# Row attention with residual, layer norm and a top-2 mixture of experts

A Trainium2 kernel in raw Bass, and a series of changes to it. Each change is traced through the code, then its result is given.

The kernel cuts 2304 tokens into eight chunks of 288 and runs them through a software pipeline in which PE, ACT, DVE and Pool execute the same `steps`, from -3 to 8, on different chunks. PE projects, scores and attends through fixed PSUM banks, ACT evacuates some of the banks and computes exponentials and rstd values, and DVE does softmax, residual, top-2 routing and slot positions. Pool scatters each token's normed row, id and gate twice, once per chosen expert, into `slots` with indirect DMAs, and a second loop runs `NT` expert tiles over those slots. Buffers such as `qs`, `km` and `rows` alternate by chunk parity. All order between engines comes from counting semaphores, with waits on chunk number plus one and a credit where a buffer starts free.

## The inputs

The reference program's inputs, by name, type and shape:

~~~text
x: float32 [4, 128, 24, 24]
L0_conv_w_qkv: float32 [384, 128]
L0_conv_w_out: float32 [128, 128]
L0_conv_b_out: float32 [128]
L0_ffn_W_gate: float32 [128, 16]
L0_ffn_W1: float32 [16, 128, 256]
L0_ffn_W2: float32 [16, 256, 128]
~~~

## The kernel

This version passes the check below. Parts that the changes do not touch are left out, as marked.

~~~python
from contextlib import ExitStack
import numpy as np
import concourse.bass as bass
from concourse import mybir
F32 = mybir.dt.float32
BF16 = mybir.dt.bfloat16
I32 = mybir.dt.int32
U32 = mybir.dt.uint32
ALU = mybir.AluOpType
ACT = mybir.ActivationFunctionType
AX = mybir.AxisListType
P = 128
B, C, H, W = 4, 128, 24, 24
HEADS = 8
HD = C // HEADS
SCALE = HD ** -0.5
E = 16
HID = 256
NHALF = HID // P
EPS_C = 1e-6
EPS_T = 1e-5
TOK = B * H * W
RG = 4
WP = 32
GT = RG * W
NG = 3
CT = NG * GT
CR = NG * RG
NCH = TOK // CT
HF = 2
HQ = HEADS // HF
NP = HEADS // 2
TOPK = 2
TS = 128
CAP = TOK + TS
RW = C + 4
ID, GATE = C, C + 1
NT = (TOPK * TOK + E * (TS - 1)) // TS + 1
XB = 8
WB = 4
HEAD = NT % XB
LOOPS = NT // XB - 1
YROWS = TOPK * TOK
WARM = 6
KEEP = 2
IN_RANGE = "clamped where the tile table is worked out"
SKIP = 8192
def build(nc, x, w_qkv, w_out, b_out, w_gate, w1, w2, out):
    x_v = x.rearrange("b c h w -> c b (h w)")
    out_v = out.rearrange("b c h w -> c b (h w)")
    slots = nc.dram_tensor("slots", (E * CAP, RW), F32, kind="Internal").ap()
    y_rows = nc.dram_tensor("y_rows", (YROWS, C), F32, kind="Internal").ap()
    ctx = ExitStack()
    with ctx:
        def sb(name, shape, dt=F32):
            return ctx.enter_context(nc.sbuf_tensor(name, shape, dt))
        def sem(name):
            return ctx.enter_context(nc.semaphore(name))
        x_sb = sb("x_sb", [P, TOK])
        t_sb = sb("t_sb", [P, TOK])
        wqkv_sb = sb("wqkv_sb", [P, 3, C])
        wout_sb = sb("wout_sb", [P, C])
        wT = sb("wT", [P, 4, C])
        bo = sb("bo", [P, 1])
        wg = sb("wg", [P, E])
        w_sb = sb("w_sb", [P, E, HID + NHALF * C])
        id_wg = sb("id_wg", [P, P + E])
        ident, wgc = id_wg[:, 0:P], id_wg[:, P:]
        cmat = sb("cmat", [P, P])
        avg = sb("avg", [P, P])
# ... lines 71 to 153 left out
        NY = TOK // P
        FB = 4
        YB = [(m, min(m + FB, NY)) for m in range(0, NY, FB)]
# ... lines 157 to 159 left out
        ps = ctx.enter_context(nc.psum_tensor("ps", [P, 8 * 512], F32))
        def bank(i, n=512, p=P):
            return ps[0:p, i * 512:i * 512 + n]
        XC_Q, VAR_K, S0, AV0, V_B, PJ_B, TR_B, POS_B = 0, 1, 2, 4, 4, 5, 6, 7
        TL = ps[0:GT, TR_B * 512:TR_B * 512 + NG * (C + E)]
        POS = ps[0:GT, POS_B * 512:POS_B * 512 + NG * E]
        CNT = ps[0:P, POS_B * 512 + 64:POS_B * 512 + 64 + E]
        TAB = ps[0:P, POS_B * 512 + 128:POS_B * 512 + 128 + 3 * NT]
# ... lines 168 to 195 left out
        s_e = sem("s_e")
        s_et = sem("s_et")
        s_av = sem("s_av")
        s_av0 = sem("s_av0")
        s_o = sem("s_o")
        s_pj = sem("s_pj")
        s_t = sem("s_t")
        s_tcp = sem("s_tcp")
        s_lg = sem("s_lg")
        s_tl = sem("s_tl")
        s_st = sem("s_st")
        s_rows = sem("s_rows")
        s_m0 = sem("s_m0")
        s_mt = sem("s_mt")
        s_gx = sem("s_gx")
        s_pos = sem("s_pos")
        s_pb = sem("s_pb")
        s_macc = sem("s_macc")
        s_meta = sem("s_meta")
        s_scat = [sem(f"s_scat{i}") for i in range(2)]
        s_cnt = sem("s_cnt")
        s_facts = sem("s_facts")
        s_tabp = sem("s_tabp")
        s_tab = sem("s_tab")
        s_ld = [sem(f"s_ld{i}") for i in range(XB)]
# ... lines 221 to 238 left out
        NCST = 12
        CREDIT = 1
        TPI = 2
        def has(k):
            return not isinstance(k, int) or 0 <= k < NCH
        def steps(eng, step):
            for n in range(-3, 1):
                step(n, n % 2)
            with eng.Fori(0, (NCH - 4) // 2) as i:
                for j in (1, 2):
                    step(i * 2 + j, j % 2)
            for n in range(NCH - 3, NCH + 1):
                step(n, n % 2)
        def tiles(eng, step, last=NT):
            for j in range(HEAD):
                step(0, j)
            with eng.Fori(0, LOOPS) as i:
                for j in range(HEAD, HEAD + XB):
                    step(i, j)
            for t in range(HEAD + LOOPS * XB, last):
                step(0, t)
        def used(i, j):
            return i * 16 + 16 * (j // XB + 1)
        block = ctx.enter_context(nc.Block())
        @block.sync
        def _(sp):
            sp.dma_start(x_sb[:, 0:TOK // B], x_v[:, 0, :]).then_inc(s_xin[0], 16)
            sp.dma_start(wqkv_sb[:, :, :], w_qkv.rearrange("(a o) c -> o a c", a=3)).then_inc(s_win, 16)
            sp.dma_start(x_sb[:, TOK // B:].rearrange("c (b n) -> c b n", b=B - 1),
                         x_v[:, 1:, :]).then_inc(s_xin[1], 16)
            sp.wait_ge(s_cstv, 2)
            sp.dma_start(slots.rearrange("(e p) w -> p e w", e=E)[0:TS, :, :],
                         pad_rows[:, :].unsqueeze(1).broadcast_to([P, E, RW])).then_inc(s_pre, 16)
            sp.wait_ge(s_xin[1], 16)
            sp.dma_start(w_sb[:, :, 0:HID], w1.rearrange("e d h -> d e h")).then_inc(s_wl, 16)
            for f in range(NHALF):
                sp.dma_start(w_sb[:, :, HID + f * C:HID + (f + 1) * C],
                             w2[:, f * P:(f + 1) * P, :].rearrange("e p d -> p e d")).then_inc(s_wl, 16)
            sp.sem_inc(s_free, TPI)
            with sp.Fori(0, NCH // TPI) as i:
                for c in range(TPI):
                    sp.wait_ge(s_scat[c], i * (16 * TOPK * NG) + 16 * TOPK * NG)
                    sp.sem_inc(s_free, 1)
            sp.wait_ge(s_tab, 1)
            sp.wait_ge(s_pre, 16)
            sp.wait_ge(s_scat[0], 16 * TOPK * NG * NCH // 2)
            sp.wait_ge(s_scat[1], 16 * TOPK * NG * NCH // 2)
            def load(off, i, j):
                sp.dma_start(xs[j % XB][:, :], slots[bass.DynSlice(off, TS), :]).then_inc(s_ld[j % XB], 16)
            def offsets(t, n):
                return nc.values_load_multi_w_load_instructions(
                    rowoff[0:1, bass.ds(t, n)], engines=(sp.engine,), min_val=0, max_val=E * CAP - TS,
                    skip_runtime_bounds_check_because=IN_RANGE)[1]
            for j0 in range(0, XB, 4):
                for j, off in enumerate(offsets(j0, 4)):
                    load(off, 0, j0 + j)
            def reload(i, j, off):
                t = i * XB + j
                sp.wait_ge(s_trx, t + 1)
                sp.wait_ge(s_ret, t + 1)
                load(off, i, j)
            for j, off in enumerate(offsets(XB, HEAD)):
                reload(0, j, off)
            with sp.Fori(0, LOOPS) as i:
                for j, off in enumerate(offsets(i * XB + HEAD + XB, XB)):
                    reload(i, HEAD + j, off)
            for b in range(XB):
                sp.wait_ge(s_ysc[b], 16 * len(range(b, NT, XB)))
            y_v = y_rows.rearrange("(k n p) d -> p k n d", k=TOPK, p=P)
            for b, (n0, n1) in enumerate(YB):
                for k in range(TOPK):
                    sp.dma_start(yk[:, k, n0 * C:n1 * C].rearrange("p (n d) -> p n d", d=C),
                                 y_v[:, k, n0:n1, :]).then_inc(s_yk[b], 16)
            for b in range(B):
                sp.wait_ge(s_fin, -(-(b + 1) * (TOK // B) // (FB * P)))
                sp.dma_start(out_v[:, b, :], fin[:, b * (TOK // B):(b + 1) * (TOK // B)]).then_inc(s_out, 16)
            sp.wait_ge(s_out, 16 * B)
        @block.gpsimd
        def _(pool):
            g = nc.gpsimd
            for free in (s_ids, s_tcp):
                pool.sem_inc(free, CREDIT)
            g.memset(chunk_step[:, :, :], float(CT))
            g.memset(ident[:, :], 0.0).then_inc(s_cst, 1)
            g.memset(tri[:, :], 0.0).then_inc(s_cst, 1)
            g.memset(hmask[:, :], 1.0).then_inc(s_cst, 1)
            pool.wait_ge(s_cst, 3)
            g.affine_select(out=ident[:, :], in_=ident[:, :], compare_op=ALU.not_equal, fill=1.0,
                            base=0, pattern=[[-1, P]], channel_multiplier=1).then_inc(s_cst, 1)
            g.affine_select(out=tri[:, :], in_=tri[:, :], compare_op=ALU.is_ge, fill=1.0,
                            base=0, pattern=[[-1, GT]], channel_multiplier=1).then_inc(s_cst, 1)
            g.affine_select(out=hmask[:, :], in_=hmask[:, :], compare_op=ALU.is_ge, fill=0.0,
                            base=0, pattern=[[-HD, HEADS]], channel_multiplier=1).then_inc(s_cst, 1)
            pool.wait_ge(s_cst, 6)
            g.affine_select(out=hmask[:, :], in_=hmask[:, :], compare_op=ALU.is_ge, fill=0.0,
                            base=HD - 1, pattern=[[HD, HEADS]], channel_multiplier=-1).then_inc(s_cst, 1)
            exact = dict(allow_small_or_imprecise_dtypes=True)
            g.iota(iota_e[:, :], pattern=[[1, E]], base=0, channel_multiplier=0, **exact).then_inc(s_cst, 1)
            g.iota(ebase[:, :], pattern=[[CAP, E]], base=0, channel_multiplier=0, **exact).then_inc(s_cst, 1)
            g.iota(ids[:, :, :], pattern=[[TOK, TOPK], [GT, NG]], base=0, channel_multiplier=1,
                   **exact).then_inc(s_cst, 1)
            g.iota(iota_s[:, :], pattern=[[0, 1]], base=0, channel_multiplier=TS, **exact).then_inc(s_cst, 1)
            g.iota(iota_p[:, :], pattern=[[0, 1]], base=0, channel_multiplier=1, **exact).then_inc(s_cst, 1)
            pool.wait_ge(s_pre, 16)
            def step(n, c):
                if has(n):
                    pool.wait_ge(s_t, n + 1)
                    pool.sem_inc(s_carrier, 1)
                    g.tensor_copy(t_sb[:, bass.ds(n * CT, CT)], tc[c][:, :]).then_inc(s_tcp, 1)
                m, o = n - 1, 1 - c
                if has(m):
                    pool.wait_ge(s_meta, m + 1)
                    pool.sem_inc(s_carrier, 1)
                    for k in range(TOPK):
                        for gr in range(NG):
                            g.indirect_dma_start(
                                out=slots[:, :],
                                out_offset=bass.IndirectOffsetOnAxis(
                                    ap=dest[o][:, k * NG + gr:k * NG + gr + 1], axis=0),
                                in_=rows[o][:, k, gr, :], in_offset=None).then_inc(s_scat[o], 16)
                    g.tensor_tensor(ids[:, :, :], ids[:, :, :], chunk_step[:, :, :], ALU.add).then_inc(s_ids, 1)
            steps(pool, step)
            def scatter_outputs(i, j):
                b = j % XB
                pool.wait_ge(s_y, i * XB + j + 1)
                pool.sem_inc(s_carrier, 1)
                g.indirect_dma_start(
                    out=y_rows[:, :], out_offset=bass.IndirectOffsetOnAxis(ap=ret[b][:, 0:1], axis=0),
                    in_=y_sb[b][:, :], in_offset=None,
                    bounds_check=YROWS - 1, oob_is_err=False).then_inc(s_ysc[b], 16)
            tiles(pool, scatter_outputs)
        @block.scalar
        def _(act):
            a = nc.scalar
            act.dma_start(wout_sb[:, :], w_out).then_inc(s_win, 16)
            act.dma_start(wg[:, :], w_gate).then_inc(s_win, 16)
            act.dma_start(bo[:, :], b_out.rearrange("(c a) -> c a", a=1)).then_inc(s_win, 16)
            act.preload_act_table_set("natural_log_exp_and_others")
            act.wait_ge(s_cst, NCST)
            def turned_weights():
                act.wait_ge(s_wtp, 1)
                a.activation(wT[:, :, :], bank(S0).rearrange("p (a c) -> p a c", a=4), ACT.Copy).then_inc(s_wt, 1)
                act.wait_ge(s_wtp, 2)
                a.activation(wgc[:, :], bank(S0 + 1, E), ACT.Copy).then_inc(s_wt, 1)
            def squares(k, c):
                act.wait_ge(s_xc, k + 1)
                a.activation(sq[c][:, :], bank(XC_Q, CT), ACT.Square).then_inc(s_sq, 1)
            def channel_rstd(k):
                act.wait_ge(s_var, k + 1)
                if not isinstance(k, int) or k > 0:
                    act.wait_ge(s_xn, k)
                a.activation(lnv[:, :], bank(VAR_K, CT), ACT.Ln, bias=eps_c[:, 0:1]).then_inc(s_lnv, 1)
                act.wait_ge(s_lnv, k + 1)
                a.activation(rstd[:, :], lnv[:, :], ACT.Exp, scale=-0.5).then_inc(s_rs, 1)
            def queries(k, c):
                act.wait_ge(s_qp, k + 1)
                a.activation(qs[c][:, :].rearrange("p (a w) -> p a w", w=WP)[:, :, 0:W],
                             bank(XC_Q, CT).rearrange("p (a w) -> p a w", w=W), ACT.Copy).then_inc(s_q, 1)
            def masked_keys(k, c):
                act.wait_ge(s_kp, k + 1)
                for hq in range(HQ):
                    last = a.activation(km[c][:, hq, :], bank(VAR_K, CT), ACT.Identity,
                                        bias=zero_c[:, 0:1], scale=kmask[:, hq:hq + 1])
                last.then_inc(s_km, 1)
            def values(k, c):
                act.wait_ge(s_vp, k + 1)
                a.activation(vs[c][:, :], bank(V_B, NG * C), ACT.Copy).then_inc(s_vs, 1)
            def exps(k, c):
                act.wait_ge(s_sub, k + 1)
                a.activation(ex[c][:, :, 0:W], es[c][:, :, :], ACT.Exp).then_inc(s_e, 1)
            def first_heads(n, c):
                act.wait_ge(s_av, n + 1)
                a.activation(av0[:, :].rearrange("p (r n) -> p r n", r=RG), av_view[:, :, 0, :], ACT.Identity,
                             bias=zero_c[:, 0:1], scale=pmask[:, 0:1]).then_inc(s_av0, 1)
            def token_rows(n):
                act.wait_ge(s_lg, n + 1)
                if not isinstance(n, int) or n > 0:
                    act.wait_ge(s_rows, n)
                a.activation(tl_sb[:, :], TL, ACT.Copy).then_inc(s_tl, 1)
            def token_rstd(m):
                act.wait_ge(s_bmv, m + 1)
                a.activation(lnv2[:, :], bmv[:, :, 1], ACT.Ln, bias=eps_t[0:GT, 0:1]).then_inc(s_lnv2, 1)
                act.wait_ge(s_lnv2, m + 1)
                a.activation(rstd2[:, :], lnv2[:, :], ACT.Exp, scale=-0.5).then_inc(s_rs2, 1)
            def normed_rows(m, c):
                act.wait_ge(s_st, m + 1)
                act.wait_ge(s_free, m + 1)
                for gr in range(NG):
                    last = a.activation(rows[c][:, 0, gr, 0:C], tl_sb[:, gr * (C + E):gr * (C + E) + C],
                                        ACT.Identity, bias=nmr[:, gr:gr + 1], scale=rstd2[:, gr:gr + 1])
                last.then_inc(s_rows, 1)
            def gate_exps(m):
                act.wait_ge(s_m0, m + 1)
                for gr in range(NG):
                    a.activation(junk[:, gr, :], lg[:, gr, :], ACT.Exp, bias=nm0[:, gr:gr + 1],
                                 accum_out=esum[:, gr:gr + 1])
                a.activation(e2[:, :], dm[:, :], ACT.Exp).then_inc(s_gx, 1)
            def step(n, c):
                o = 1 - c
                if has(n + 3):
                    squares(n + 3, o)
                    channel_rstd(n + 3)
                if isinstance(n, int) and n == -3:
                    turned_weights()
                if has(n - 1):
                    token_rstd(n - 1)
                if has(n + 1):
                    exps(n + 1, o)
                if has(n):
                    first_heads(n, c)
                if has(n + 3):
                    queries(n + 3, o)
                if has(n - 1):
                    normed_rows(n - 1, o)
                if has(n + 3):
                    masked_keys(n + 3, o)
                if has(n + 2):
                    values(n + 2, c)
                if has(n):
                    token_rows(n)
                if has(n - 1):
                    gate_exps(n - 1)
            act.wait_ge(s_cstv, 2)
            steps(act, step)
            def take_xT(i, j):
                act.wait_ge(s_trx, i * XB + j + 1)
                a.activation(xT[j % 2][:, :], bank(j % 2, TS), ACT.Copy).then_inc(s_xT, 1)
            def gelu(i, j):
                act.wait_ge(s_h, i * XB + j + 1)
                a.activation(hT[j % 2][:, :, :].rearrange("p f s -> p (f s)"), bank(2 + j % 2, HID),
                             ACT.Gelu).then_inc(s_g, 1)
            def tile(i, j):
                last = isinstance(i, int)
                if not last or j + 2 < NT:
                    take_xT(i, j + 2)
                if not last or j + 1 < NT:
                    gelu(i, j + 1)
# ... lines 476 to 480 left out
        def _(dve):
# ... lines 482 to 499 left out
            v.tensor_tensor(kmask[:, :], hscale[:, 0, :], hscale[:, 1, :], ALU.add)
            v.tensor_scalar(cmat[:, :], ident[:, :], -1.0 / C, None, ALU.add).then_inc(s_cstv, 1)
            v.memset(ones[:, :], 1.0)
            v.memset(one_e[:, :], 1.0)
# ... lines 504 to 512 left out
            def layer_norm(k, c):
                dve.wait_ge(s_rs, k + 1)
                v.tensor_tensor(xn[c][:, :].rearrange("p (a w) -> p a w", w=WP)[:, :, 0:W],
                                bank(XC_Q, CT).rearrange("p (a w) -> p a w", w=W),
                                rstd[:, :].rearrange("p (a w) -> p a w", w=W), ALU.mult).then_inc(s_xn, 1)
            NS = HF * NG * HQ
            def row_max(k, c):
                dve.wait_ge(s_s, k + 1)
                v.tensor_reduce(mx[:, :].rearrange("p (f a) -> p f a", f=HF), s_view, AX.X,
                                ALU.max).then_inc(s_mx, 1)
                dve.wait_ge(s_mx, k + 1)
                v.tensor_tensor(es[c][:, :, :].rearrange("p (f a) j -> p f a j", f=HF), s_view,
                                mx[:, :].rearrange("p (f a) -> p f a", f=HF).unsqueeze(3)
                                .broadcast_to([P, HF, NG * HQ, W]), ALU.subtract).then_inc(s_sub, 1)
            def row_sum(k, c):
                dve.wait_ge(s_e, k + 1)
                v.tensor_reduce(den[:, :], ex[c][:, :, 0:W], AX.X, ALU.add).then_inc(s_den, 1)
                dve.wait_ge(s_den, k + 1)
                v.reciprocal(rden[:, :], den[:, :]).then_inc(s_rden, 1)
            def normalise(k, c):
                dve.wait_ge(s_rden, k + 1)
                v.tensor_tensor(ex[c][:, :, 0:W], ex[c][:, :, 0:W],
                                rden[:, :].unsqueeze(2).broadcast_to([P, NS, W]), ALU.mult).then_inc(s_nrm, 1)
            def turn(k, c):
                dve.wait_ge(s_nrm, k + 1)
                v.transpose(exT[c][:, :, :].rearrange("p a w -> p (a w)"),
                            ex[c][:, :, :].rearrange("p a w -> p (a w)")).then_inc(s_et, 1)
            def attn_out(n, c):
                dve.wait_ge(s_av0, n + 1)
                v.scalar_tensor_tensor(o_sb[c][:, :].rearrange("p (r n) -> p r n", r=RG), av_view[:, :, 1, :],
                                       pmask[:, 1:2], av0[:, :].rearrange("p (r n) -> p r n", r=RG),
                                       ALU.mult, ALU.add).then_inc(s_o, 1)
            def residual(n, c):
                dve.wait_ge(s_pj, n + 1)
                if not isinstance(n, int) or n >= 2:
                    dve.wait_ge(s_tcp, n - 1 + CREDIT)
                v.scalar_tensor_tensor(tc[c][:, :], bank(PJ_B, CT), bo[:, 0:1], x_sb[:, bass.ds(n * CT, CT)],
                                       ALU.add, ALU.add).then_inc(s_t, 1)
            def token_stats(m):
                dve.wait_ge(s_tl, m + 1)
                for gr in range(NG):
                    last = v.bn_stats(bst[:, gr, :], tl_sb[:, gr * (C + E):gr * (C + E) + C])
                last.then_inc(s_bst, 1)
                dve.wait_ge(s_win, 64)
                dve.wait_ge(s_bst, m + 1)
                for gr in range(NG):
                    last = v.bn_aggr(bmv[:, gr, :], bst[:, gr, :])
                last.then_inc(s_bmv, 1)
            def mean_term(m):
                dve.wait_ge(s_bmv, m + 1)
                dve.wait_ge(s_rs2, m + 1)
                v.scalar_tensor_tensor(nmr[:, :], bmv[:, :, 0], -1.0, rstd2[:, :], ALU.mult,
                                       ALU.mult).then_inc(s_st, 1)
            def logits(m):
                v.tensor_tensor(lg[:, :, :], tl_sb[:, :].rearrange("p (g e) -> p g e", g=NG)[:, :, C:],
                                rstd2[:, :].unsqueeze(2).broadcast_to([GT, NG, E]), ALU.mult).then_inc(s_lgs, 1)
            def top2(m):
                dve.wait_ge(s_win, 64)
                dve.wait_ge(s_lgs, m + 1)
                for gr in range(NG):
                    last = v.max(m8[:, gr, :], lg[:, gr, :])
                last.then_inc(s_m8, 1)
                dve.wait_ge(s_win, 64)
                dve.wait_ge(s_m8, m + 1)
                for gr in range(NG):
# ... lines 578 to 580 left out
                v.tensor_scalar(nm0[:, :], m8[:, :, 0], -1.0, None, ALU.mult).then_inc(s_m0, 1)
                dve.wait_ge(s_i8, m + 1)
                v.tensor_copy(idx[:, :, :], i8[:, :, 0:TOPK].rearrange("p g k -> p k g")).then_inc(s_idx, 1)
                dve.wait_ge(s_idx, m + 1)
                v.tensor_tensor(oh[:, :, :].rearrange("p k (g e) -> p (k g) e", e=E),
                                iota_e[0:GT, :].unsqueeze(1).broadcast_to([GT, TOPK * NG, E]),
                                idx[:, :, :].rearrange("p k g -> p (k g)").unsqueeze(2)
                                .broadcast_to([GT, TOPK * NG, E]), ALU.is_equal).then_inc(s_oh, 1)
                dve.wait_ge(s_oh, m + 1)
                v.tensor_tensor(mt[:, :, :].rearrange("p g e -> p (g e)"), oh[:, 0, :], oh[:, 1, :],
                                ALU.add).then_inc(s_mt, 1)
            def slot_rows(m, c):
                dve.wait_ge(s_rows, m + 1)
                v.tensor_copy(rows[c][:, 1, :, 0:C], rows[c][:, 0, :, 0:C])
                dve.wait_ge(s_mt, m + 1)
                v.tensor_reduce(msum[:, :], mt[:, :, :].rearrange("p g e -> p e g"), AX.X,
                                ALU.add).then_inc(s_ms, 1)
                dve.wait_ge(s_pos, m + 1)
                v.tensor_tensor(posb[:, :].rearrange("p (g e) -> p g e", g=NG),
                                POS.rearrange("p (g e) -> p g e", g=NG),
                                ebase[0:GT, :].unsqueeze(1).broadcast_to([GT, NG, E]), ALU.add).then_inc(s_pb, 1)
                dve.wait_ge(s_ms, m + 1)
                v.tensor_tensor(macc[:, :], macc[:, :], msum[:, :], ALU.add).then_inc(s_ma, 1)
                dve.wait_ge(s_pb, m + 1 + CREDIT)
                v.tensor_tensor(prod[:, :, :], oh[:, :, :], posb[:, :].unsqueeze(1)
                                .broadcast_to([GT, TOPK, NG * E]), ALU.mult).then_inc(s_pr, 1)
                dve.wait_ge(s_ma, m + 1)
                v.tensor_copy(maccb[:, :], macc[:, :]).then_inc(s_macc, 1)
                dve.wait_ge(s_pr, m + 1)
                v.tensor_reduce(destf[:, :], prod[:, :, :].rearrange("p k (g e) -> p (k g) e", e=E), AX.X,
                                ALU.add).then_inc(s_df, 1)
                dve.wait_ge(s_gx, m + 1)
                v.reciprocal(rg[:, :], esum[:, :]).then_inc(s_rg, 1)
                dve.wait_ge(s_free, m + 1)
                dve.wait_ge(s_df, m + 1)
                v.tensor_copy(dest[c][:, :], destf[:, :])
                dve.wait_ge(s_ids, m + CREDIT)
                v.tensor_copy(rows[c][:, :, :, ID].bitcast(U32), ids[:, :, :])
                dve.wait_ge(s_rg, m + 1)
                v.tensor_copy(rows[c][:, 0, :, GATE], rg[:, :])
                v.tensor_tensor(rows[c][:, 1, :, GATE], rg[:, :], e2[:, :], ALU.mult).then_inc(s_meta, 1)
            def step(n, c):
                o = 1 - c
                if has(n - 1):
                    token_stats(n - 1)
                if has(n + 1):
                    row_max(n + 1, o)
                if has(n + 3):
                    layer_norm(n + 3, o)
                if has(n - 1):
                    mean_term(n - 1)
                    logits(n - 1)
                if has(n + 1):
                    row_sum(n + 1, o)
                if has(n):
                    attn_out(n, c)
                if has(n + 1):
                    normalise(n + 1, o)
                if has(n):
                    residual(n, c)
                if has(n - 1):
                    top2(n - 1)
                if has(n + 1):
                    turn(n + 1, o)
                if has(n - 1):
                    slot_rows(n - 1, o)
            steps(dve, step)
            step_no = [0]
            def then(*steps_of_one_level):
                for ins in steps_of_one_level:
                    ins.then_inc(s_v, 1)
                    step_no[0] += 1
                dve.wait_ge(s_v, step_no[0])
            dve.wait_ge(s_cnt, 1)
            then(v.tensor_copy(cnt[:, :], CNT),
                 v.tensor_scalar(nt_i[:, :], CNT, float(TS - 1), None, ALU.add))
            then(v.tensor_scalar(nt_i[:, :], nt_i[:, :], TS.bit_length() - 1, None, ALU.logical_shift_right))
            then(v.tensor_copy(nt_f[:, :], nt_i[:, :]))
            then(v.tensor_tensor_scan(ct_f[:, :], one_e[:, :], nt_f[:, :], 0.0, ALU.mult, ALU.add))
# ... lines 660 to 681 left out
            def ahead(off, i, j):
                b = j % XB
                dve.wait_ge(s_ld[b], used(i, j))
                if j >= XB:
                    dve.wait_ge(s_ysc[b], used(i, j - XB))
                elif not isinstance(i, int):
                    dve.wait_ge(s_ysc[b], i * 16)
                v.tensor_copy(gate[b][:, :], xs[b][:, GATE:GATE + 1])
                v.tensor_tensor(ret[b][:, :], xs[b][:, ID:ID + 1].bitcast(U32), skip[:, bass.ds(i * XB + j, 1)],
                                ALU.add).then_inc(s_ret, 1)
                v.tensor_copy(we[j % WB][:, :], w_flat[:, bass.ds(off, HID + NHALF * C)]).then_inc(s_we, 1)
            def expert_offsets(t, n):
                return nc.values_load_multi_w_load_instructions(
                    woff[0:1, bass.ds(t, n)], engines=(dve.engine,), min_val=0,
                    max_val=(E - 1) * (HID + NHALF * C), skip_runtime_bounds_check_because=IN_RANGE)[1]
            def gated(i, j):
                dve.wait_ge(s_yp, i * XB + j + 1)
                v.tensor_scalar(y_sb[j % XB][:, :], bank(6 + j % 2, C), gate[j % XB][:, :], None,
                                ALU.mult).then_inc(s_y, 1)
            def run(i, j0, offs):
                for j, off in enumerate(offs):
                    gated(i, j0 + j - 1)
                    ahead(off, i, j0 + j + 2)
# ... lines 705 to 715 left out
            def both(b, n0, n1):
                dve.wait_ge(s_yk[b], 16 * TOPK)
                v.tensor_tensor(ysum[:, n0 * C:n1 * C], yk[:, 0, n0 * C:n1 * C], yk[:, 1, n0 * C:n1 * C],
                                ALU.add).then_inc(s_ys, 1)
            def last_sum(b, n0, n1):
                dve.wait_ge(s_yt, b + 1)
                v.tensor_tensor(fin[:, n0 * P:n1 * P], ps[:, n0 * P:n1 * P], t_sb[:, n0 * P:n1 * P],
                                ALU.add).then_inc(s_fin, 1)
            both(0, *YB[0])
            for b in range(len(YB)):
                if b + 1 < len(YB):
                    both(b + 1, *YB[b + 1])
                last_sum(b, *YB[b])
        @block.tensor
        def _(pe):
            mm = nc.tensor.matmul
            pe.wait_ge(s_cstv, 1)
            for _ in range(WARM):
                mm(bank(7), zeros[:, 0:P], zeros[:, :], start=True, stop=True)
            pe.wait_ge(s_cst, NCST)
            pe.wait_ge(s_cstv, 2)
            pe.wait_ge(s_xin[0], 16)
            def turn_weights():
                pe.wait_ge(s_win, 64)
                for k in range(3):
                    nc.tensor.transpose(bank(S0)[:, k * C:(k + 1) * C], wqkv_sb[:, k, :], ident[:, :])
                nc.tensor.transpose(bank(S0)[:, 3 * C:4 * C], wout_sb[:, :], ident[:, :]).then_inc(s_wtp, 1)
                mm(bank(S0 + 1, E), cmat[:, :], wg[:, :], start=True, stop=True).then_inc(s_wtp, 1)
                pe.wait_ge(s_wt, 2)
            def centre(k):
                if isinstance(k, int) and k == 2:
                    pe.wait_ge(s_xin[1], 16)
                if not isinstance(k, int) or k > 0:
                    pe.wait_ge(s_q, k)
                mm(bank(XC_Q, CT), cmat[:, :], x_sb[:, bass.ds(k * CT, CT)], start=True,
                   stop=True).then_inc(s_xc, 1)
            def variance(k, c):
                pe.wait_ge(s_sq, k + 1)
                if not isinstance(k, int) or k > 0:
                    pe.wait_ge(s_km, k)
                mm(bank(VAR_K, CT), avg[:, :], sq[c][:, :], start=True, stop=True).then_inc(s_var, 1)
            def query_proj(k, c):
                pe.wait_ge(s_xn, k + 1)
                mm(bank(XC_Q, CT), wT[:, 0, :], xn[c][:, :].rearrange("p (a w) -> p a w", w=WP)[:, :, 0:W],
                   start=True, stop=True).then_inc(s_qp, 1)
            def key_proj(k, c):
                mm(bank(VAR_K, CT), wT[:, 1, :], xn[c][:, :].rearrange("p (a w) -> p a w", w=WP)[:, :, 0:W],
                   start=True, stop=True).then_inc(s_kp, 1)
            def value_rows(k, c):
                if isinstance(k, int) and k == 1:
                    pe.wait_ge(s_vs, 1)
                elif not isinstance(k, int) or k > 1:
                    pe.wait_ge(s_o, k - 1)
                for gr in range(NG):
                    last = mm(ps[:, V_B * 512 + gr * C:V_B * 512 + (gr + 1) * C], xn[c][:, gr * P:(gr + 1) * P],
                              wT[:, 2, :], start=True, stop=True)
                last.then_inc(s_vp, 1)
            def keep_clock(k):
                pe.wait_ge(s_sub, k + 1)
                for _ in range(KEEP):
                    mm(bank(S0), zeros[:, 0:P], zeros[:, :], start=True, stop=True)
            def scores(k, c, gr):
                if gr == 0:
                    if not isinstance(k, int) or k > 0:
                        pe.wait_ge(s_sub, k)
                    pe.wait_ge(s_q, k + 1)
                    pe.wait_ge(s_km, k + 1)
                    pe.sem_inc(s_carrier, 1)
                for r in range(RG):
                    row = gr * RG + r
                    for f in range(HF):
                        col = (S0 + f) * 512 + gr * HQ * W
                        last = mm(ps[r * 32:(r + 1) * 32, col:col + HQ * W],
                                  qs[c][f * 64:(f + 1) * 64, row * WP:(row + 1) * WP],
                                  km[c][f * 64:(f + 1) * 64, :, row * W:(row + 1) * W],
                                  start=True, stop=True)
                if gr == NG - 1:
                    last.then_inc(s_s, 1)
            def attend_ready(n):
                pe.wait_ge(s_vs, n + 2 if has(n + 1) else n + 1)
                if not isinstance(n, int) or n > 0:
                    pe.wait_ge(s_tl, n)
                    pe.wait_ge(s_pb, n - 1 + CREDIT)
                pe.wait_ge(s_et, n + 1)
                pe.sem_inc(s_carrier, 1)
            def attend(n, c, gr):
                for p in range(NP):
                    for r in range(RG):
                        a0 = (2 * p // HQ) * NG * HQ + gr * HQ + 2 * p % HQ
                        out_ap = av_view[p * 32:(p + 1) * 32, r, :, gr * W:(gr + 1) * W]
                        last = mm(out_ap, vs[c][r * 32:(r + 1) * 32, gr * C + p * 32:gr * C + (p + 1) * 32],
                                  exT[c][r * 32:(r + 1) * 32, a0:a0 + 2, 0:W], start=True, stop=True)
                if gr == NG - 1:
                    last.then_inc(s_av, 1)
            def out_proj(n, c):
                pe.wait_ge(s_o, n + 1)
                mm(bank(PJ_B, CT), wT[:, 3, :],
                   o_sb[c][:, :].rearrange("p (r g i) -> p g r i", r=RG, g=NG), start=True, stop=True).then_inc(s_pj, 1)
            def token_major(n, c):
                pe.wait_ge(s_t, n + 1)
                for gr in range(NG):
                    last = mm(TL[:, gr * (C + E):(gr + 1) * (C + E)], tc[c][:, gr * GT:(gr + 1) * GT],
                              id_wg[:, :], start=True, stop=True)
                last.then_inc(s_lg, 1)
            def places(m):
                pe.wait_ge(s_macc, m + CREDIT)
                pe.wait_ge(s_mt, m + 1)
                for gr in range(NG):
                    col = POS[:, gr * E:(gr + 1) * E]
                    mm(col, ones[:, 0:GT], maccb[:, :], start=True, stop=False)
                    for before in range(gr):
                        mm(col, ones[:, 0:GT], mt[:, before, :], start=False, stop=False)
                    last = mm(col, tri[:, :], mt[:, gr, :], start=False, stop=True)
                last.then_inc(s_pos, 1)
            def counts():
                pe.wait_ge(s_macc, NCH + CREDIT)
                mm(CNT, ones[:, :], maccb[:, :], start=True, stop=True).then_inc(s_cnt, 1)
            def step(n, c):
                o = 1 - c
                if has(n + 1):
                    scores(n + 1, o, 1)
                    scores(n + 1, o, 2)
                if has(n + 3):
                    centre(n + 3)
                if has(n):
                    attend_ready(n)
                    attend(n, c, 0)
                if has(n + 3):
                    variance(n + 3, o)
                if isinstance(n, int) and n == -3:
                    turn_weights()
                if has(n):
                    attend(n, c, 1)
                    attend(n, c, 2)
                if has(n + 1):
                    keep_clock(n + 1)
                if has(n + 3):
                    query_proj(n + 3, o)
                    key_proj(n + 3, o)
                if has(n):
                    out_proj(n, c)
                if has(n + 2):
                    value_rows(n + 2, c)
                if has(n):
                    token_major(n, c)
                if has(n + 2):
                    scores(n + 2, c, 0)
                if has(n - 1):
                    places(n - 1)
                if isinstance(n, int) and n == NCH:
                    counts()
            steps(pe, step)
            pe.wait_ge(s_facts, 1)
            for k in range(3):
                last = mm(TAB[:, k * NT:(k + 1) * NT], vals[0:NT, k:k + 1].broadcast_to([NT, P]),
                          ident[0:NT, 0:NT], start=True, stop=True)
            last.then_inc(s_tabp, 1)
            def rows_T(i, j):
                pe.wait_ge(s_ld[j % XB], used(i, j))
                nc.tensor.transpose(bank(j % 2, TS), xs[j % XB][:, 0:C], ident[:, :]).then_inc(s_trx, 1)
            def hidden(i, j):
                pe.wait_ge(s_we, i * XB + j + 1)
                pe.wait_ge(s_xT, i * XB + j + 1)
                for f in range(NHALF):
                    last = mm(ps[:, (2 + j % 2) * 512 + f * TS:(2 + j % 2) * 512 + (f + 1) * TS],
                              we[j % WB][:, f * P:(f + 1) * P], xT[j % 2][:, :], start=True, stop=True)
                last.then_inc(s_h, 1)
            def outputs(i, j):
                if isinstance(i, int) and j == NT - 1:
                    pe.wait_ge(s_y, NT - 2)
                pe.wait_ge(s_g, i * XB + j + 1)
                for f in range(NHALF):
                    last = mm(bank(6 + j % 2, C), hT[j % 2][:, f, :],
                              we[j % WB][:, HID + f * C:HID + (f + 1) * C], start=(f == 0), stop=(f == NHALF - 1))
                last.then_inc(s_yp, 1)
            def tile(i, j):
                last = isinstance(i, int)
                if not last or j + 2 < NT:
                    rows_T(i, j + 2)
                if not last or j + 1 < NT:
                    hidden(i, j + 1)
                outputs(i, j)
# ... lines 898 to 907 left out
_INS = ["x", "L0_conv_w_qkv", "L0_conv_w_out", "L0_conv_b_out", "L0_ffn_W_gate", "L0_ffn_W1", "L0_ffn_W2"]
def kernel(**inputs):
# ... lines 910 to 913 left out
    for name in _INS:
        a = np.ascontiguousarray(inputs[name])
        arrays[f"in_{name}"] = a
        args.append(nc.dram_tensor(f"in_{name}", a.shape, mybir.dt.from_np(a.dtype), kind="ExternalInput").ap())
    out = nc.dram_tensor("out_x", (B, C, H, W), F32, kind="ExternalOutput").ap()
# ... lines 919 to 922 left out
~~~

## The check

Each version is built for the chip and then run in the instruction-level simulator with its race detector on. The run must end, and the outputs must be finite and agree with the reference within bounds. A version can fail by a data race (a PSUM bank conflict among them), a semaphore race, a deadlock, NaN or inf, wrong values, a read of memory that it has not written, or a refusal by the build. The simulator fills memory that was never written with NaN and refuses most reads of bytes that still belong to an earlier tile.

## Change 1, to the kernel above

This one passes the check and is taken as given; some later changes start from it.

~~~diff
--- before.py
+++ after.py
@@ -205,6 +205,7 @@
         s_tl = sem("s_tl")
         s_st = sem("s_st")
         s_rows = sem("s_rows")
+        s_rows2 = sem("s_rows2")
         s_m0 = sem("s_m0")
         s_mt = sem("s_mt")
         s_gx = sem("s_gx")
@@ -347,6 +348,10 @@
                     g.tensor_copy(t_sb[:, bass.ds(n * CT, CT)], tc[c][:, :]).then_inc(s_tcp, 1)
                 m, o = n - 1, 1 - c
                 if has(m):
+                    pool.wait_ge(s_rows, m + 1)
+                    pool.sem_inc(s_carrier, 1)
+                    g.tensor_copy(rows[o][:, 1, :, 0:C], rows[o][:, 0, :, 0:C]).then_inc(s_rows2, 1)
+                    pool.wait_ge(s_rows2, m + 1)
                     pool.wait_ge(s_meta, m + 1)
                     pool.sem_inc(s_carrier, 1)
                     for k in range(TOPK):
@@ -437,6 +442,7 @@
                 o = 1 - c
                 if has(n + 3):
                     squares(n + 3, o)
+                if has(n + 3):
                     channel_rstd(n + 3)
                 if isinstance(n, int) and n == -3:
                     turned_weights()
@@ -590,8 +596,6 @@
                 v.tensor_tensor(mt[:, :, :].rearrange("p g e -> p (g e)"), oh[:, 0, :], oh[:, 1, :],
                                 ALU.add).then_inc(s_mt, 1)
             def slot_rows(m, c):
-                dve.wait_ge(s_rows, m + 1)
-                v.tensor_copy(rows[c][:, 1, :, 0:C], rows[c][:, 0, :, 0:C])
                 dve.wait_ge(s_mt, m + 1)
                 v.tensor_reduce(msum[:, :], mt[:, :, :].rearrange("p g e -> p e g"), AX.X,
                                 ALU.add).then_inc(s_ms, 1)
@@ -629,6 +633,7 @@
                     layer_norm(n + 3, o)
                 if has(n - 1):
                     mean_term(n - 1)
+                if has(n - 1):
                     logits(n - 1)
                 if has(n + 1):
                     row_sum(n + 1, o)
@@ -832,9 +837,6 @@
                 mm(CNT, ones[:, :], maccb[:, :], start=True, stop=True).then_inc(s_cnt, 1)
             def step(n, c):
                 o = 1 - c
-                if has(n + 1):
-                    scores(n + 1, o, 1)
-                    scores(n + 1, o, 2)
                 if has(n + 3):
                     centre(n + 3)
                 if has(n):
@@ -846,20 +848,24 @@
                     turn_weights()
                 if has(n):
                     attend(n, c, 1)
+                if has(n + 2):
+                    scores(n + 2, c, 0)
+                if has(n):
                     attend(n, c, 2)
-                if has(n + 1):
-                    keep_clock(n + 1)
+                if has(n + 2):
+                    scores(n + 2, c, 1)
                 if has(n + 3):
                     query_proj(n + 3, o)
+                if has(n + 3):
                     key_proj(n + 3, o)
                 if has(n):
                     out_proj(n, c)
                 if has(n + 2):
+                    scores(n + 2, c, 2)
+                if has(n + 2):
                     value_rows(n + 2, c)
                 if has(n):
                     token_major(n, c)
-                if has(n + 2):
-                    scores(n + 2, c, 0)
                 if has(n - 1):
                     places(n - 1)
                 if isinstance(n, int) and n == NCH:
~~~

## Change 2, on top of change 1

This one passes the check and is taken as given; a later change starts from it.

~~~diff
--- before.py
+++ after.py
@@ -41,7 +41,7 @@
 HEAD = NT % XB
 LOOPS = NT // XB - 1
 YROWS = TOPK * TOK
-WARM = 6
+WARM = 10
 KEEP = 2
 IN_RANGE = "clamped where the tile table is worked out"
 SKIP = 8192
@@ -263,8 +263,8 @@
         block = ctx.enter_context(nc.Block())
         @block.sync
         def _(sp):
+            sp.dma_start(wqkv_sb[:, :, :], w_qkv.rearrange("(a o) c -> o a c", a=3)).then_inc(s_win, 16)
             sp.dma_start(x_sb[:, 0:TOK // B], x_v[:, 0, :]).then_inc(s_xin[0], 16)
-            sp.dma_start(wqkv_sb[:, :, :], w_qkv.rearrange("(a o) c -> o a c", a=3)).then_inc(s_win, 16)
             sp.dma_start(x_sb[:, TOK // B:].rearrange("c (b n) -> c b n", b=B - 1),
                          x_v[:, 1:, :]).then_inc(s_xin[1], 16)
             sp.wait_ge(s_cstv, 2)
@@ -380,11 +380,10 @@
             act.dma_start(bo[:, :], b_out.rearrange("(c a) -> c a", a=1)).then_inc(s_win, 16)
             act.preload_act_table_set("natural_log_exp_and_others")
             act.wait_ge(s_cst, NCST)
-            def turned_weights():
-                act.wait_ge(s_wtp, 1)
-                a.activation(wT[:, :, :], bank(S0).rearrange("p (a c) -> p a c", a=4), ACT.Copy).then_inc(s_wt, 1)
-                act.wait_ge(s_wtp, 2)
-                a.activation(wgc[:, :], bank(S0 + 1, E), ACT.Copy).then_inc(s_wt, 1)
+            act.wait_ge(s_wtp, 1)
+            a.activation(wT[:, :, :], bank(1).rearrange("p (a c) -> p a c", a=4), ACT.Copy).then_inc(s_wt, 1)
+            act.wait_ge(s_wtp, 2)
+            a.activation(wgc[:, :], bank(0, E), ACT.Copy).then_inc(s_wt, 1)
             def squares(k, c):
                 act.wait_ge(s_xc, k + 1)
                 a.activation(sq[c][:, :], bank(XC_Q, CT), ACT.Square).then_inc(s_sq, 1)
@@ -444,8 +443,6 @@
                     squares(n + 3, o)
                 if has(n + 3):
                     channel_rstd(n + 3)
-                if isinstance(n, int) and n == -3:
-                    turned_weights()
                 if has(n - 1):
                     token_rstd(n - 1)
                 if has(n + 1):
@@ -649,6 +646,7 @@
                     turn(n + 1, o)
                 if has(n - 1):
                     slot_rows(n - 1, o)
+            dve.wait_ge(s_win, 64)
             steps(dve, step)
             step_no = [0]
             def then(*steps_of_one_level):
@@ -738,15 +736,14 @@
             for _ in range(WARM):
                 mm(bank(7), zeros[:, 0:P], zeros[:, :], start=True, stop=True)
             pe.wait_ge(s_cst, NCST)
+            pe.wait_ge(s_win, 64)
+            for k in range(3):
+                nc.tensor.transpose(ps[:, 512 + k * C:512 + (k + 1) * C], wqkv_sb[:, k, :], ident[:, :])
+            nc.tensor.transpose(ps[:, 512 + 3 * C:512 + 4 * C], wout_sb[:, :], ident[:, :]).then_inc(s_wtp, 1)
             pe.wait_ge(s_cstv, 2)
+            mm(bank(0, E), cmat[:, :], wg[:, :], start=True, stop=True).then_inc(s_wtp, 1)
+            pe.wait_ge(s_wt, 2)
             pe.wait_ge(s_xin[0], 16)
-            def turn_weights():
-                pe.wait_ge(s_win, 64)
-                for k in range(3):
-                    nc.tensor.transpose(bank(S0)[:, k * C:(k + 1) * C], wqkv_sb[:, k, :], ident[:, :])
-                nc.tensor.transpose(bank(S0)[:, 3 * C:4 * C], wout_sb[:, :], ident[:, :]).then_inc(s_wtp, 1)
-                mm(bank(S0 + 1, E), cmat[:, :], wg[:, :], start=True, stop=True).then_inc(s_wtp, 1)
-                pe.wait_ge(s_wt, 2)
             def centre(k):
                 if isinstance(k, int) and k == 2:
                     pe.wait_ge(s_xin[1], 16)
@@ -775,6 +772,9 @@
                     last = mm(ps[:, V_B * 512 + gr * C:V_B * 512 + (gr + 1) * C], xn[c][:, gr * P:(gr + 1) * P],
                               wT[:, 2, :], start=True, stop=True)
                 last.then_inc(s_vp, 1)
+            def fill(n, k):
+                for _ in range(k if isinstance(n, int) and not has(n + 3) else 0):
+                    mm(ps[:, POS_B * 512 + 256:(POS_B + 1) * 512], zeros[:, 0:P], zeros[:, 0:256], start=True, stop=True)
             def keep_clock(k):
                 pe.wait_ge(s_sub, k + 1)
                 for _ in range(KEEP):
@@ -837,23 +837,27 @@
                 mm(CNT, ones[:, :], maccb[:, :], start=True, stop=True).then_inc(s_cnt, 1)
             def step(n, c):
                 o = 1 - c
+                if has(n + 1):
+                    scores(n + 1, o, 1)
+                if has(n + 1):
+                    scores(n + 1, o, 2)
                 if has(n + 3):
                     centre(n + 3)
                 if has(n):
                     attend_ready(n)
                     attend(n, c, 0)
+                if has(n):
+                    fill(n, 2)
                 if has(n + 3):
                     variance(n + 3, o)
-                if isinstance(n, int) and n == -3:
-                    turn_weights()
                 if has(n):
                     attend(n, c, 1)
-                if has(n + 2):
-                    scores(n + 2, c, 0)
+                if has(n):
+                    fill(n, 2)
                 if has(n):
                     attend(n, c, 2)
-                if has(n + 2):
-                    scores(n + 2, c, 1)
+                if has(n + 1):
+                    keep_clock(n + 1)
                 if has(n + 3):
                     query_proj(n + 3, o)
                 if has(n + 3):
@@ -861,11 +865,11 @@
                 if has(n):
                     out_proj(n, c)
                 if has(n + 2):
-                    scores(n + 2, c, 2)
+                    value_rows(n + 2, c)
+                if has(n):
+                    token_major(n, c)
                 if has(n + 2):
-                    value_rows(n + 2, c)
-                if has(n):
-                    token_major(n, c)
+                    scores(n + 2, c, 0)
                 if has(n - 1):
                     places(n - 1)
                 if isinstance(n, int) and n == NCH:
~~~

## Change 3, on top of change 2

~~~diff
--- before.py
+++ after.py
@@ -844,16 +844,18 @@
                 if has(n + 3):
                     centre(n + 3)
                 if has(n):
+                    fill(n, 4)
+                if has(n):
                     attend_ready(n)
                     attend(n, c, 0)
                 if has(n):
-                    fill(n, 2)
+                    fill(n, 4)
                 if has(n + 3):
                     variance(n + 3, o)
                 if has(n):
                     attend(n, c, 1)
                 if has(n):
-                    fill(n, 2)
+                    fill(n, 4)
                 if has(n):
                     attend(n, c, 2)
                 if has(n + 1):
~~~

The change adds a `fill(n, 4)` ahead of `attend_ready` and raises the two later `fill` calls from two matmuls to four. Two things are to be checked: whether the columns that `fill` writes stay clear of `av_view` and `POS`, and whether the matmuls issued before the wait on `s_pb` cannot meet `slot_rows` still reading bank `POS_B`.

`fill` issues matmuls only for a static `n` with `has(n + 3)` false, which with `has(n)` means steps 5, 6 and 7. Each writes columns 256 to 511 of bank 7 on 128 partitions. `POS` is 48 columns from column 0 on 96 partitions, so the two share no byte. The layout of `av_view` is not printed and does not decide the matter: the Trainium skill's page "PSUM — Partial Sum Buffer" asks for guarding by bank and quadrant, not by address.

`places(n - 2)` closes step `n - 1` and raises `s_pos`, on which `slot_rows(n - 2)` reads `POS` and raises `s_pb`. In step 5, PE then issues groups 1 and 2 of `scores(6)`, which contain no wait, skips `centre(8)`, and reaches `fill(5, 4)`. The wait that covers the read, `pe.wait_ge(s_pb, n - 1 + CREDIT)` in `attend_ready`, comes only after those four matmuls.

The two later `fill` calls stand behind that wait. The first does not: PE writes bank 7 in quadrants 0 to 2 with nothing ordering it after DVE's read for chunk 3.

Verdict: it fails with a data race.

Result: the version failed with a data race.

~~~text
PsumBankConflict: PSUM bank conflict (core 0): PE WRITE(ps) and the earlier DVE READ(ps) both use PSUM bank 7, partitions 0-31, and nothing orders them: the earlier instruction is DVE instruction #190 and engine PE is only synchronized with DVE instructions through #187. Two engines may not access one 2048-byte PSUM bank within the same 32-partition quadrant at the same time, reads included and whether or not their bytes overlap (here partitions 0-95 on DVE and 0-127 on PE): the bank is one single-ported RAM per partition and the hardware does not arbitrate. On trn2 the NEFF runs to completion and NRT reports TRAINIUM_NC_ERROR_TYPE_PSUM_COLLISION (NRT_EXEC_COMPLETED_WITH_ERR, code 1004), a colliding read can return corrupted data and a colliding Activation or DVE write is mostly dropped; measured for every pairing of a PE write, an Activation read or write and a DVE read or write in one block, clean across quadrants and across banks. Order the two with a semaphore wait, or put them on different banks. (neuron-cc's scheduler fences such pairs, in a pass concourse does not run; Tile serializes the accesses to each PSUM bank.)
[cut]
~~~

## Change 4, to the kernel above

~~~diff
--- before.py
+++ after.py
@@ -41,7 +41,7 @@
 HEAD = NT % XB
 LOOPS = NT // XB - 1
 YROWS = TOPK * TOK
-WARM = 6
+WARM = 10
 KEEP = 2
 IN_RANGE = "clamped where the tile table is worked out"
 SKIP = 8192
@@ -205,6 +205,7 @@
         s_tl = sem("s_tl")
         s_st = sem("s_st")
         s_rows = sem("s_rows")
+        s_rows2 = sem("s_rows2")
         s_m0 = sem("s_m0")
         s_mt = sem("s_mt")
         s_gx = sem("s_gx")
@@ -347,6 +348,10 @@
                     g.tensor_copy(t_sb[:, bass.ds(n * CT, CT)], tc[c][:, :]).then_inc(s_tcp, 1)
                 m, o = n - 1, 1 - c
                 if has(m):
+                    pool.wait_ge(s_rows, m + 1)
+                    pool.sem_inc(s_carrier, 1)
+                    g.tensor_copy(rows[o][:, 1, :, 0:C], rows[o][:, 0, :, 0:C]).then_inc(s_rows2, 1)
+                    pool.wait_ge(s_rows2, m + 1)
                     pool.wait_ge(s_meta, m + 1)
                     pool.sem_inc(s_carrier, 1)
                     for k in range(TOPK):
@@ -437,6 +442,7 @@
                 o = 1 - c
                 if has(n + 3):
                     squares(n + 3, o)
+                if has(n + 3):
                     channel_rstd(n + 3)
                 if isinstance(n, int) and n == -3:
                     turned_weights()
@@ -590,8 +596,6 @@
                 v.tensor_tensor(mt[:, :, :].rearrange("p g e -> p (g e)"), oh[:, 0, :], oh[:, 1, :],
                                 ALU.add).then_inc(s_mt, 1)
             def slot_rows(m, c):
-                dve.wait_ge(s_rows, m + 1)
-                v.tensor_copy(rows[c][:, 1, :, 0:C], rows[c][:, 0, :, 0:C])
                 dve.wait_ge(s_mt, m + 1)
                 v.tensor_reduce(msum[:, :], mt[:, :, :].rearrange("p g e -> p e g"), AX.X,
                                 ALU.add).then_inc(s_ms, 1)
@@ -629,6 +633,7 @@
                     layer_norm(n + 3, o)
                 if has(n - 1):
                     mean_term(n - 1)
+                if has(n - 1):
                     logits(n - 1)
                 if has(n + 1):
                     row_sum(n + 1, o)
@@ -834,6 +839,7 @@
                 o = 1 - c
                 if has(n + 1):
                     scores(n + 1, o, 1)
+                if has(n + 1):
                     scores(n + 1, o, 2)
                 if has(n + 3):
                     centre(n + 3)
@@ -846,6 +852,7 @@
                     turn_weights()
                 if has(n):
                     attend(n, c, 1)
+                if has(n):
                     attend(n, c, 2)
                 if has(n + 1):
                     keep_clock(n + 1)
~~~

The change moves the copy into `rows[c][:, 1, :, 0:C]` from `slot_rows` to the Pool engine under a new semaphore `s_rows2`, raises `WARM` to 10 and splits some conditions. Two things are to be checked: whether Pool's copy runs after `normed_rows` and completes before the scatters, and whether `mean_term` still cannot overwrite `nmr` before `normed_rows` has read it.

`normed_rows(m)` raises `s_rows` on its last activation, once per chunk, and Pool waits for `m + 1` before copying. The copy raises `s_rows2` once per chunk, and Pool waits for `m + 1` there before the six indirect DMAs, so the copy has completed when they read. Its target is free: `normed_rows(m)` itself waited for `s_free` at `m + 1`, which SP reaches, from a start of 2, only after chunk `m - 2` delivered 96 counts on its `s_scat`. DVE writes columns 128 and 129, the copy columns 0 to 127. The copy lies between its producer and its readers.

`mean_term(m)` writes `nmr` after `dve.wait_ge(s_bmv, m + 1)`, which `token_stats(m)` raises behind `dve.wait_ge(s_tl, m + 1)`. `s_tl` comes from `token_rows(m)`, which for `m` above 0 first executes `act.wait_ge(s_rows, n)` with `n` = `m`. That count means `normed_rows(m - 1)` has read `nmr`, so the chain does not need the deleted wait.

The split conditions keep every call in place, and the ten warm-up matmuls write zeros before any step.

Verdict: it passes the check.

Result: the version passed the check.

## Change 5, on top of change 1

~~~diff
--- before.py
+++ after.py
@@ -837,6 +837,9 @@
                 mm(CNT, ones[:, :], maccb[:, :], start=True, stop=True).then_inc(s_cnt, 1)
             def step(n, c):
                 o = 1 - c
+                if has(n + 1):
+                    scores(n + 1, o, 1)
+                    scores(n + 1, o, 2)
                 if has(n + 3):
                     centre(n + 3)
                 if has(n):
@@ -856,12 +859,12 @@
                     scores(n + 2, c, 1)
                 if has(n + 3):
                     query_proj(n + 3, o)
+                if has(n + 2):
+                    scores(n + 2, c, 2)
                 if has(n + 3):
                     key_proj(n + 3, o)
                 if has(n):
                     out_proj(n, c)
-                if has(n + 2):
-                    scores(n + 2, c, 2)
                 if has(n + 2):
                     value_rows(n + 2, c)
                 if has(n):
~~~

The change adds `scores(n + 1, o, 1)` and `scores(n + 1, o, 2)` at the head of the step and moves `scores(n + 2, c, 2)` between `query_proj` and `key_proj`. Two things are to be checked: whether `s_s` rises exactly once per chunk, as `row_max` counts it, and whether every write to the `S0` banks is ordered against the reads by `row_max`.

Chunk `k` now gets all three groups in step `k - 2`, through the `scores(n + 2, c, ...)` calls, and groups 1 and 2 again at the head of step `k - 1`. Each call with `gr == NG - 1` raises `s_s`, so it rises twice per chunk, while `row_max(k)` waits for `k + 1`. In step -2 the count reaches 1 for chunk 0; the head of step -1 makes it 2, still for chunk 0, and that already satisfies `row_max(1)` before any score of chunk 1 exists.

An earlier fault comes from the same calls. The waits in `scores` sit under `if gr == 0:`, so the repeated groups carry none. With `s_s` at 1, `row_max(0)` reads 288 columns of banks 2 and 3. PE meanwhile passes `key_proj(1)` and `value_rows(0)`, neither of which waits for `row_max(0)`, and `scores(0, ...)` with `gr` 1 writes columns 96 to 191 of the same banks.

Only the first increment of `s_s` stands between the engines, and the repeated matmuls follow it. `row_max(0)` precedes `row_max(1)` on DVE, so this unordered pair is met first.

Verdict: it fails with a data race.

Result: the version failed with a data race.

~~~text
PsumBankConflict: PSUM bank conflict (core 0): DVE READ(ps) and the earlier PE WRITE(ps) both use PSUM bank 2, partitions 0-31, and nothing orders them: the earlier instruction is PE instruction #47 and engine DVE is only synchronized with PE instructions through #42. Two engines may not access one 2048-byte PSUM bank within the same 32-partition quadrant at the same time, reads included and whether or not their bytes overlap (here partitions 0-31 on PE and 0-127 on DVE): the bank is one single-ported RAM per partition and the hardware does not arbitrate. On trn2 the NEFF runs to completion and NRT reports TRAINIUM_NC_ERROR_TYPE_PSUM_COLLISION (NRT_EXEC_COMPLETED_WITH_ERR, code 1004), a colliding read can return corrupted data and a colliding Activation or DVE write is mostly dropped; measured for every pairing of a PE write, an Activation read or write and a DVE read or write in one block, clean across quadrants and across banks. Order the two with a semaphore wait, or put them on different banks. (neuron-cc's scheduler fences such pairs, in a pass concourse does not run; Tile serializes the accesses to each PSUM bank.)
[cut]
~~~

## Change 6, to the kernel above

~~~diff
--- before.py
+++ after.py
@@ -205,6 +205,7 @@
         s_tl = sem("s_tl")
         s_st = sem("s_st")
         s_rows = sem("s_rows")
+        s_rows2 = sem("s_rows2")
         s_m0 = sem("s_m0")
         s_mt = sem("s_mt")
         s_gx = sem("s_gx")
@@ -590,8 +591,6 @@
                 v.tensor_tensor(mt[:, :, :].rearrange("p g e -> p (g e)"), oh[:, 0, :], oh[:, 1, :],
                                 ALU.add).then_inc(s_mt, 1)
             def slot_rows(m, c):
-                dve.wait_ge(s_rows, m + 1)
-                v.tensor_copy(rows[c][:, 1, :, 0:C], rows[c][:, 0, :, 0:C])
                 dve.wait_ge(s_mt, m + 1)
                 v.tensor_reduce(msum[:, :], mt[:, :, :].rearrange("p g e -> p e g"), AX.X,
                                 ALU.add).then_inc(s_ms, 1)
@@ -629,6 +628,7 @@
                     layer_norm(n + 3, o)
                 if has(n - 1):
                     mean_term(n - 1)
+                if has(n - 1):
                     logits(n - 1)
                 if has(n + 1):
                     row_sum(n + 1, o)
@@ -858,8 +858,6 @@
                     value_rows(n + 2, c)
                 if has(n):
                     token_major(n, c)
-                if has(n + 2):
-                    scores(n + 2, c, 0)
                 if has(n - 1):
                     places(n - 1)
                 if isinstance(n, int) and n == NCH:
~~~

The change deletes the `s_rows` wait and the `rows` copy from `slot_rows`, declares `s_rows2`, splits a condition, and removes the call `scores(n + 2, c, 0)`. Two things are to be checked: whether the first group's columns of the `S0` banks are written for each chunk before `row_max` reads them, and whether `rows[c][:, 1, :, 0:C]` is filled before the scatters read it.

`scores` with `gr` = 0 wrote columns 0 to 95 of banks 2 and 3; the remaining calls cover columns 96 to 287 and still raise `s_s`. `row_max(0)` starts on `s_s` at 1 and reads `HF` x 12 x 24 values, 288 columns in each bank. What came before is `turn_weights` in step -3: four transposes fill all 512 columns of bank 2, but `mm(bank(S0 + 1, E), ...)` fills only 16 columns of bank 3. `keep_clock(0)` writes bank 2 alone and waits for `s_sub`, which `row_max(0)` itself raises. Columns 16 to 95 of bank 3 are unwritten when the reduction reads them, and columns 0 to 95 of bank 2 hold turned weights instead of scores.

The second half of `rows` is a second fault: `normed_rows` fills half 0, `slot_rows` now sets only `ID` and `GATE`, and the scatters with `k` = 1 read all 132 columns. Pool reaches them in step 1, behind `s_meta` at 1 from `slot_rows(0)`, which DVE issues two steps after `row_max(0)`. The read of unwritten `ps` is met first.

Verdict: it reads memory that it has not written, or goes out of bounds.

Result: the version read memory that it had not written, or went out of bounds.

~~~text
RuntimeError: Attempt to read data for psum tensor ps (id: 1) accessed memory that's partially uninitialized
~~~
